# A change to a kernel

A Trainium2 kernel in raw Bass. Each change is traced through the code before it is run; then its result is given, and at the end why.

## The inputs

From the reference program:

~~~python
kernel_name = 'mk_adj_preln_d1_adj_r2_bc9330'
_drawn_inputs = setup_inputs
def setup_inputs(seed: int=0):
    np.random.seed(seed)
    _w = jnp.asarray
    def _rec_inputs():
        import jax
        import jax.numpy as jnp
        _gk = jax.random.key(seed)
        x = -0.0002928 + 1 * jax.random.normal(jax.random.fold_in(_gk, 1), (64, 128, 256), jnp.float32)
        _a = jax.random.bernoulli(jax.random.fold_in(_gk, 2), 0.125, (64, 128, 128))
        adj = _a.astype(jnp.int32)
        return (x, adj)
    x, adj = _rec_inputs()
    def _L0_gnn_setup():
        import jax, jax.numpy as jnp
        import numpy as np
        L = 3
        D = 256
        B, N = (8, 512)
        EPS = 1e-05
        def layernorm(x, gamma, beta):
            mu = jnp.mean(x, axis=-1, keepdims=True)
            var = jnp.var(x, axis=-1, keepdims=True)
            return (x - mu) * jax.lax.rsqrt(var + EPS) * gamma + beta
        key = jax.random.key(seed)
        ks = jax.random.split(key, 12)
        s = 1.0 / np.sqrt(D)
        node_features = jax.random.normal(ks[0], (B, N, D), dtype=jnp.float32)
        adjacency_matrix = jax.random.randint(ks[1], (B, N, N), 0, 2, dtype=jnp.int32)
        return {'node_features': node_features, 'adjacency_matrix': adjacency_matrix, 'attn_w': jax.random.normal(ks[2], (L, 2 * D), dtype=jnp.float32) * (1.0 / np.sqrt(2 * D)), 'attn_b': jax.random.normal(ks[3], (L,), dtype=jnp.float32) * 0.01, 'W1': jax.random.normal(ks[4], (L, D, 4 * D), dtype=jnp.float32) * s, 'b1': jnp.zeros((L, 4 * D), dtype=jnp.float32), 'W2': jax.random.normal(ks[5], (L, 4 * D, D), dtype=jnp.float32) * (1.0 / np.sqrt(4 * D)), 'b2': jnp.zeros((L, D), dtype=jnp.float32), 'g1': jnp.ones((L, D), dtype=jnp.float32), 'beta1': jnp.zeros((L, D), dtype=jnp.float32), 'g2': jnp.ones((L, D), dtype=jnp.float32), 'beta2': jnp.zeros((L, D), dtype=jnp.float32)}
    _L0_gnn_all = _L0_gnn_setup()
    _L0_gnn_in = {k: v for k, v in _L0_gnn_all.items() if k in ('attn_w', 'attn_b', 'W1', 'b1', 'W2', 'b2', 'g1', 'beta1', 'g2', 'beta2')}
    del _L0_gnn_all
    return {'x': x, 'adj': adj, 'L0_gnn_attn_w': _L0_gnn_in['attn_w'], 'L0_gnn_attn_b': _L0_gnn_in['attn_b'], 'L0_gnn_W1': _L0_gnn_in['W1'], 'L0_gnn_b1': _L0_gnn_in['b1'], 'L0_gnn_W2': _L0_gnn_in['W2'], 'L0_gnn_b2': _L0_gnn_in['b2'], 'L0_gnn_g1': _L0_gnn_in['g1'], 'L0_gnn_beta1': _L0_gnn_in['beta1'], 'L0_gnn_g2': _L0_gnn_in['g2'], 'L0_gnn_beta2': _L0_gnn_in['beta2']}
def setup_inputs(seed=0):
    import zlib
    import numpy as np
    out = dict(_drawn_inputs(seed))
    spreads = {'L0_gnn_b1': (0.0, 0.1),
     'L0_gnn_b2': (0.0, 0.1),
     'L0_gnn_g1': (1.0, 0.2),
     'L0_gnn_beta1': (0.0, 0.1),
     'L0_gnn_g2': (1.0, 0.2),
     'L0_gnn_beta2': (0.0, 0.1)}
    factors = {'L0_gnn_attn_b': 64.0}
    for name, (base, spread) in spreads.items():
        noise = np.random.default_rng([zlib.crc32(name.encode()), seed]).standard_normal(out[name].shape)
        drawn = base * np.exp(spread * noise) if base else spread * noise
        out[name] = jnp.asarray(drawn.astype(out[name].dtype))
    for name, factor in factors.items():
        out[name] = (out[name] * factor).astype(out[name].dtype)
    return out
~~~

## The kernel

This version passes the check below. Parts that the changes do not touch are left out, as marked.

~~~python
from contextlib import ExitStack
import concourse.bass as bass
from concourse import mybir
from concourse.alu_op_type import AluOpType as ALU
ACT = mybir.ActivationFunctionType
AX_X = mybir.AxisListType.X
F32 = mybir.dt.float32
F32R = mybir.dt.float32r
BF16 = mybir.dt.bfloat16
I32 = mybir.dt.int32
P = 128
GPI = 4
TOK = GPI * P
EPS = 1e-5
SLOPE = 0.2
BIG = 3.0e38
LAG = 2
def gnn_kernel(nc, x, adj, attn_w, attn_b, W1, b1, W2, b2, g1, beta1, g2, beta2, out):
    B, N, D = x.shape
    L, _, HID = W1.shape
    assert N == P and D % P == 0 and HID % P == 0 and B % GPI == 0
    ITEMS = B // GPI
    KD = D // P
    KH = HID // P
    BANKS = GPI * D // 512
    PER = GPI // BANKS
    STEPS = L * ITEMS
    assert KH % 4 == 0 and ITEMS % 2 == 0 and BANKS == 2 and KD == 2 and GPI * P == 512
    with ExitStack() as ctx:
        def sb(name, shape, dt=F32):
            return ctx.enter_context(nc.sbuf_tensor(name, shape, dt))
        def ps(name, shape):
            return ctx.enter_context(nc.psum_tensor(name, shape, F32))
        def sem(name):
            return ctx.enter_context(nc.semaphore(name))
        xs = sb("xs", [P, ITEMS, GPI, D])
        masked = sb("masked", [P, ITEMS, GPI, P], BF16)
        sij = sb("sij", [P, ITEMS, 2 * GPI])
        W1hi = sb("W1hi", [P, KD, HID], F32R)
        W1lo = sb("W1lo", [P, KD, HID], F32R)
        W2hi = sb("W2hi", [P, KH, D], F32R)
        W2lo = sb("W2lo", [P, KH, D], F32R)
        W1raw = sb("W1raw", [P, KD, HID])
        W2raw = sb("W2raw", [P, KH, D])
        aw = sb("aw", [P, L, 2, D])
# ... lines 46 to 59 stand in the diff
        eT = sb("eT", [P, GPI, P])
        tmax = sb("tmax", [P, GPI])
        negm = sb("negm", [P, GPI])
        den = sb("den", [P, GPI])
# ... lines 64 to 98 stand in the diff
        in_bn = sem("in_bn")
        in_mv = sem("in_mv")
        in_rs = sem("in_rs")
        in_nmr = sem("in_nmr")
# ... lines 103 to 109 stand in the diff
        t_ready = sem("t_ready")
        max_steps = sem("max_steps")
        exp_done = sem("exp_done")
        et_ready = sem("et_ready")
        et_copied = sem("et_copied")
        rden_ready = sem("rden_ready")
        agg_ready = sem("agg_ready")
        r_done = sem("r_done")
        bn1 = sem("bn1")
        mv1_done = sem("mv1_done")
# ... lines 120 to 127 stand in the diff
        w2_done = sem("w2_done")
        bn2 = sem("bn2")
        mv2_done = sem("mv2_done")
        f_free = sem("f_free")
        rs2_steps = sem("rs2_steps")
        x_done = sem("x_done")
        o_ready = sem("o_ready")
# ... lines 135 to 146 stand in the diff
                    body(l, 2 * j + head, 1)
                    body(l, 2 * j + head + 1, 0)
                for i in range(tail, ITEMS):
                    body(l, i, i % 2)
        def at(l, i, off):
            n = l * ITEMS + i + off
            if isinstance(n, int) and not 0 <= n < STEPS:
                return None
            return n
        def group(l, i, off):
            if isinstance(i, int):
                return (i + off) % ITEMS
# ... lines 159 to 212 stand in the diff
            nc.gpsimd.memset(ident[:, :], 0.0).then_inc(s_id, 1)
            nc.gpsimd.memset(mhalf[:, :], -0.5).then_inc(s_id, 1)
            nc.gpsimd.memset(epsc[:, :], EPS).then_inc(s_id, 1)
            pool.wait_ge(s_id, 3)
            nc.gpsimd.affine_select(out=ident[:, :], in_=ident[:, :], compare_op=ALU.not_equal, fill=1.0,
                                    base=0, pattern=[[-1, P]], channel_multiplier=1).then_inc(s_id, 1)
            def rstd(n, mv, mv_done, ve, rs, steps_sem):
                pool.wait_ge(mv_done, GPI * (n + 1))
                nc.gpsimd.tensor_tensor(ve[:, :], mv[:, :, 1], epsc[:, :], ALU.add).then_inc(steps_sem, 1)
                pool.wait_ge(steps_sem, 2 * n + 1)
                nc.gpsimd.tensor_tensor(rs[:, :], ve[:, :], mhalf[:, :], ALU.pow).then_inc(steps_sem, 1)
            def split_w1(l, c):
                cols = slice(c * P, (c + 1) * P)
                if l:
                    pool.wait_ge(u_ready, KH * (ITEMS * l - 1) + c + 1)
                nc.gpsimd.tensor_copy(W1hi[:, :, cols], W1raw[:, :, cols]).then_inc(w_hi, 1)
                pool.wait_ge(w_hi, 2 * (KH * l + c) + 1)
                nc.gpsimd.tensor_tensor(W1lo[:, :, cols], W1raw[:, :, cols], W1hi[:, :, cols].bitcast(F32),
                                        ALU.subtract).then_inc(w1_ready, 1)
            def split_w2(l, c):
                if l:
                    pool.wait_ge(w2_done, KH * (ITEMS * l - 1) + c + 1)
                nc.gpsimd.tensor_copy(W2hi[:, c, :], W2raw[:, c, :]).then_inc(w_hi, 1)
                pool.wait_ge(w_hi, 2 * (KH * l + c) + 2)
                nc.gpsimd.tensor_tensor(W2lo[:, c, :], W2raw[:, c, :], W2hi[:, c, :].bitcast(F32),
                                        ALU.subtract).then_inc(w2_ready, 1)
            def split_layer(l):
                pool.wait_ge(s_w1raw, 16 * (l + 1))
                pool.wait_ge(s_w2raw, 16 * (l + 1))
# ... lines 242 to 284 stand in the diff
                after(act, rden_ready, n)
                for q in range(GPI):
                    nc.scalar.activation(e[:, q, :], t[:, q, :], ACT.Exp, bias=negm[:, q:q + 1],
                                         accum_out=den[:, q:q + 1]).then_inc(exp_done, 1)
            def copy_eT(n):
# ... lines 290 to 301 stand in the diff
                after(act, glo_ready, m - 1)
                nc.scalar.activation(G[:, c % 2, :], U[:, c % 2, :], ACT.Gelu, bias=b1c[:, l, c:c + 1]).then_inc(gelu_done, 1)
# ... lines 304 to 320 stand in the diff
        @block.vector
# ... lines 322 to 385 stand in the diff
                for q in range(GPI):
                    nc.vector.scalar_tensor_tensor(
                        out=t[:, q, :], in0=T[:, 0, q * P:(q + 1) * P], scalar=ssc[:, p, q:q + 1],
                        in1=masked[:, g, q, :], op0=ALU.add, op1=ALU.add).then_inc(t_ready, 1)
                dve.wait_ge(t_ready, GPI * (n + 1))
                nc.vector.scalar_tensor_tensor(out=t[:, :, :], in0=t[:, :, :], scalar=SLOPE, in1=t[:, :, :],
                                               op0=ALU.mult, op1=ALU.max).then_inc(max_steps, 1)
                dve.wait_ge(max_steps, 3 * n + 1)
                nc.vector.tensor_reduce(tmax[:, :], t[:, :, :], AX_X, ALU.max).then_inc(max_steps, 1)
                dve.wait_ge(max_steps, 3 * n + 2)
                nc.vector.tensor_scalar(negm[:, :], tmax[:, :], -1.0, None, ALU.mult).then_inc(max_steps, 1)
            def reciprocal(n):
                dve.wait_ge(exp_done, GPI * (n + 1))
                nc.vector.reciprocal(rden[:, :], den[:, :]).then_inc(rden_ready, 1)
            def residual(n, g):
                dve.wait_ge(rden_ready, n + 1)
                after(dve, ht_psum, KD * n)
                for q in range(GPI):
                    dve.wait_ge(agg_ready, BANKS * n + q // PER + 1)
                    nc.vector.scalar_tensor_tensor(
                        out=r[:, q, :], in0=T[:, q // PER, (q % PER) * D:(q % PER + 1) * D],
                        scalar=rden[:, q:q + 1], in1=xs[:, g, q, :], op0=ALU.mult, op1=ALU.add).then_inc(r_done, 1)
            def statistics1(n):
                for q in range(GPI):
                    dve.wait_ge(r_done, GPI * n + q + 1)
                    nc.vector.bn_stats(st1[:, q, :], r[:, q, :]).then_inc(bn1, 1)
            def aggregate1(n):
                for q in range(GPI):
                    nc.vector.bn_aggr(mv1[:, q, :], st1[:, q, :]).then_inc(mv1_done, 1)
            def normalise1(n):
                dve.wait_ge(rs1_steps, 2 * n + 2)
                for q in range(GPI):
                    nc.vector.tensor_scalar(r[:, q, :], r[:, q, :], mv1[:, q, 0:1], rs1[:, q:q + 1],
                                            ALU.subtract, ALU.mult).then_inc(n1_done, 1)
# ... lines 420 to 431 stand in the diff
                after(dve, w2_done, m - 3)
                nc.vector.tensor_tensor(Glo[c % 4][:, :], G[:, c % 2, :], Ghi[c % 4][:, :].bitcast(F32),
                                        ALU.subtract).then_inc(glo_ready, 1)
            def f_of(p, q):
                return F[:, p, q // PER, (q % PER) * D:(q % PER + 1) * D]
            def statistics2(n, p):
                dve.wait_ge(w2_done, KH * (n + 1))
                for q in range(GPI):
                    nc.vector.bn_stats(st2[:, q, :], f_of(p, q)).then_inc(bn2, 1)
            def aggregate2(n):
                for q in range(GPI):
                    nc.vector.bn_aggr(mv2[:, q, :], st2[:, q, :]).then_inc(mv2_done, 1)
            def centre2(n, g, p, l):
                for q in range(GPI):
                    dve.wait_ge(mv2_done, GPI * n + q + 1)
                    nc.vector.scalar_tensor_tensor(out=xs[:, g, q, :], in0=f_of(p, q), scalar=mv2[:, q, 0:1],
                                                   in1=g2r[:, l, :], op0=ALU.subtract, op1=ALU.mult).then_inc(f_free, 1)
            def finish2(n, g, l):
                dve.wait_ge(rs2_steps, 2 * n + 2)
                for q in range(GPI):
# ... lines 452 to 509 stand in the diff
            dve.wait_ge(bn2, GPI * STEPS)
            aggregate2(last)
            centre2(last, ITEMS - 1, last % 2, L - 1)
            finish2(last, ITEMS - 1, L - 1)
        @block.tensor
# ... lines 515 to 528 stand in the diff
            def aggregate(n, g):
                pe.wait_ge(et_copied, n + 1)
                pe.wait_ge(t_ready, GPI * (n + 1))
                for q in range(GPI):
                    last = nc.tensor.matmul(T[:, q // PER, (q % PER) * D:(q % PER + 1) * D], eT[:, q, :],
                                            xs[:, g, q, :], start=True, stop=True, skip_group_check=True)
                    if q % PER == PER - 1:
                        last.then_inc(agg_ready, 1)
            def transpose_h(n):
                pe.wait_ge(n1_done, GPI * (n + 1))
                for k in range(KD):
                    for q in range(GPI):
                        last = nc.tensor.transpose(T[:, k, q * P:(q + 1) * P], r[:, q, k * P:(k + 1) * P], ident[:, :])
                    last.then_inc(ht_psum, 1)
            def w1(n, p, l, c, first):
                m = KH * n + c
# ... lines 545 to 551 stand in the diff
                for at_, (w, h, k) in enumerate(pairs):
                    last = nc.tensor.matmul(U[:, c % 2, :], w[:, k, cols], h[:, k, :],
                                            start=(at_ == 0), stop=(at_ == len(pairs) - 1))
# ... lines 555 to 571 stand in the diff
                    pe.wait_ge(w2_ready, KH * l + c + 1)
                pe.wait_ge(gelu_done, 2 * m + 2)
                pe.wait_ge(glo_ready, m + 1)
                for q in range(GPI):
                    toks = slice(q * P, (q + 1) * P)
                    dst = F[:, p, q // PER, (q % PER) * D:(q % PER + 1) * D]
                    for g, w in ((Ghi[c % 4], W2hi), (Ghi[c % 4], W2lo), (Glo[c % 4], W2hi)):
                        last = nc.tensor.matmul(dst, g[:, toks], w[:, c, :], start=False, stop=(c == KH - 1),
# ... lines 580 to 586 stand in the diff
            transpose_h(0)
            sj_rows(1, 1)
            def body(l, i, p):
                n, nxt, far, prev = at(l, i, 0), at(l, i, 1), at(l, i, 2), at(l, i, -1)
                first = isinstance(i, int) and i == 0
                for c in range(KH):
                    w1(n, p, l, c, first)
                    if c < LAG:
                        if prev is not None:
# ... lines 596 to 611 stand in the diff
                w2(STEPS - 1, (STEPS - 1) % 2, L - 1, c, False)
_INS = ['x', 'adj', 'L0_gnn_attn_w', 'L0_gnn_attn_b', 'L0_gnn_W1', 'L0_gnn_b1', 'L0_gnn_W2', 'L0_gnn_b2',
        'L0_gnn_g1', 'L0_gnn_beta1', 'L0_gnn_g2', 'L0_gnn_beta2']
_OUTS = [((64, 128, 256), 'float32')]
def kernel(**inputs):
    import numpy as _np
    import concourse.bacc as _bacc
    from concourse import mybir as _mybir
    from concourse.bass_utils import run_bass_kernel_spmd as _run
    nc = _bacc.Bacc("TRN2", target_bir_lowering=False, num_devices=1)
    arrays, args = {}, []
    for name in _INS:
        a = _np.ascontiguousarray(inputs[name])
        arrays[f"in_{name}_dram"] = a
        args.append(nc.dram_tensor(f"in_{name}_dram", a.shape, _mybir.dt.from_np(a.dtype), kind="ExternalInput").ap())
    for i, (shape, dtype) in enumerate(_OUTS):
        dt = _mybir.dt.from_np(_np.dtype(dtype))
# ... lines 629 to 632 left out
~~~

## The check

Each version is built for the chip and then run in the instruction-level simulator with its race detector on. The run must end, and the outputs must be finite and agree with the reference within bounds. A version can fail by a data race, a semaphore race, a deadlock, NaN or inf, wrong values, a read of memory that it has not written, or a refusal by the build. The simulator fills memory that was never written with NaN and refuses most reads of bytes that still belong to an earlier tile.

## Change 1, to the kernel above

~~~diff
--- before.py
+++ after.py
@@ -46,14 +46,13 @@
         ab = sb("ab", [P, L])
         g2r = sb("g2r", [P, L, D])
         be2r = sb("be2r", [P, L, D])
-        b2s = sb("b2s", [P, L, D], F32R)
         b1c = sb("b1c", [P, L, KH])
         g1c = sb("g1c", [P, L, KD])
         be1c = sb("be1c", [P, L, KD])
+        b2c = sb("b2c", [P, L, KD])
         ident = sb("ident", [P, P])
-        identr = sb("identr", [P, P], F32R)
-        ones = sb("ones", [P, P], F32R)
-        xin = sb("xin", [P, 2, GPI, D])
+        xin = sb("xin", [P, GPI, D])
+        adjin = sb("adjin", [P, GPI, P], I32)
         ssc = sb("ssc", [P, 2, 2 * GPI])
         t = sb("t", [P, GPI, P])
         e = sb("e", [P, GPI, P])
@@ -64,35 +63,40 @@
         rden = sb("rden", [P, GPI])
         r = sb("r", [P, GPI, D])
         hT = sb("hT", [P, KD, TOK])
+        hTb = sb("hTb", [P, KD, TOK])
         Hhi = [sb(f"Hhi{b}", [P, KD, TOK], F32R) for b in range(2)]
         Hlo = [sb(f"Hlo{b}", [P, KD, TOK], F32R) for b in range(2)]
         G = sb("G", [P, 2, TOK])
         Ghi = [sb(f"Ghi{b}", [P, TOK], F32R) for b in range(4)]
         Glo = [sb(f"Glo{b}", [P, TOK], F32R) for b in range(4)]
         junk = sb("junk", [P, 2, D], BF16)
+        st0 = sb("st0", [P, GPI, 6])
         st1 = sb("st1", [P, GPI, 6])
         st2 = sb("st2", [P, GPI, 6])
+        mv0 = sb("mv0", [P, GPI, 2])
         mv1 = sb("mv1", [P, GPI, 2])
         mv2 = sb("mv2", [P, GPI, 2])
+        ve0 = sb("ve0", [P, GPI])
         ve1 = sb("ve1", [P, GPI])
         ve2 = sb("ve2", [P, GPI])
+        rs0 = sb("rs0", [P, GPI])
         rs1 = sb("rs1", [P, GPI])
         rs2 = sb("rs2", [P, GPI])
-        nmr = sb("nmr", [P, 2, GPI])
+        nmr = sb("nmr", [P, GPI])
         mhalf = sb("mhalf", [P, GPI])
         epsc = sb("epsc", [P, GPI])
         U = ps("U", [P, 2, 512])
         F = ps("F", [P, 2, BANKS, 512])
         T = ps("T", [P, 2, 512])
         s_const = sem("s_const")
+        s_const2 = sem("s_const2")
         s_w1raw = sem("s_w1raw")
         s_w2raw = sem("s_w2raw")
-        s_xin = [sem(f"s_xin{b}") for b in range(2)]
-        s_adj = [sem(f"s_adj{b}") for b in range(2)]
+        s_xin = sem("s_xin")
+        s_adj = sem("s_adj")
         s_out = sem("s_out")
         s_id = sem("s_id")
-        s_prep = sem("s_prep")
-        s_b2z = sem("s_b2z")
+        s_b2 = sem("s_b2")
         w1_ready = sem("w1_ready")
         w2_ready = sem("w2_ready")
         w_hi = sem("w_hi")
@@ -103,7 +107,9 @@
         x0_done = sem("x0_done")
         mask_done = sem("mask_done")
         mask_ready = sem("mask_ready")
+        dots0_done = sem("dots0_done")
         dots_done = sem("dots_done")
+        s0_ready = sem("s0_ready")
         s_ready = sem("s_ready")
         s_copied = sem("s_copied")
         sjb_ready = sem("sjb_ready")
@@ -120,8 +126,9 @@
         rs1_steps = sem("rs1_steps")
         n1_done = sem("n1_done")
         ht_psum = sem("ht_psum")
-        ht_full = sem("ht_full")
-        h_split = sem("h_split")
+        h_act = sem("h_act")
+        h_lo = sem("h_lo")
+        f_open = sem("f_open")
         u_ready = sem("u_ready")
         gelu_done = sem("gelu_done")
         glo_ready = sem("glo_ready")
@@ -135,12 +142,11 @@
         x_g = x.rearrange("(i q) n d -> i n q d", q=GPI)
         out_g = out.rearrange("(i q) n d -> i n q d", q=GPI)
         adj_g = adj.rearrange("(i q) n m -> i n q m", q=GPI)
-        adjin = [e[:, :, :].bitcast(I32), eT[:, :, :].bitcast(I32)]
-        CONSTS = 9
+        CONSTS = 6
         def steps(engine, body):
             for l in range(L):
                 head = 3 if l == 0 else 1
-                tail = ITEMS - 1 if l < L - 1 else ITEMS - 3
+                tail = ITEMS - 3 if l in (0, L - 1) else ITEMS - 1
                 for i in range(head):
                     body(l, i, i % 2)
                 with engine.Fori(0, (tail - head) // 2) as j:
@@ -159,54 +165,50 @@
             return i + off if off < 2 else (i + off) % ITEMS
         def layer(l, i, off):
             return (l * ITEMS + i + off) // ITEMS if isinstance(i, int) else l
+        def has_features(l, i):
+            return l == 0 and (not isinstance(i, int) or i + 3 < ITEMS)
         def after(engine, semaphore, value):
             if not isinstance(value, int) or value > 0:
                 engine.wait_ge(semaphore, value)
         block = ctx.enter_context(nc.Block())
         @block.sync
         def _(sp):
+            def load(n):
+                if not (isinstance(n, int) and n == 0):
+                    sp.wait_ge(x0_done, GPI * n)
+                    sp.wait_ge(mask_done, n)
+                sp.dma_start(xin[:, :, :], x_g[n, :, :, :]).then_inc(s_xin, 16)
+                sp.dma_start(adjin[:, :, :], adj_g[n, :, :, :]).then_inc(s_adj, 16)
+            load(0)
             sp.dma_start(aw[:, :, :, :].rearrange("p l a d -> p (l a d)"),
                          attn_w.rearrange("l a -> (l a)").partition_broadcast(P)).then_inc(s_const, 16)
             sp.dma_start(ab[:, :], attn_b.partition_broadcast(P)).then_inc(s_const, 16)
-            def load(j, b):
-                if not (isinstance(j, int) and j == 0):
-                    sp.wait_ge(x0_done, GPI * (2 * j + b - 1))
-                    sp.wait_ge(mask_done, 2 * j + b - 1)
-                sp.dma_start(xin[:, b, :, :], x_g[2 * j + b, :, :, :]).then_inc(s_xin[b], 16)
-                sp.dma_start(adjin[b], adj_g[2 * j + b, :, :, :]).then_inc(s_adj[b], 16)
-            load(0, 0)
-            load(0, 1)
+            for dst, src in ((g1c, g1), (be1c, beta1), (b2c, b2), (b1c, b1)):
+                sp.dma_start(dst[:, :, :], src.rearrange("l (k p) -> p l k", p=P),
+                             allow_slow_non_contiguous=True).then_inc(s_const, 16)
+            load(1)
             sp.dma_start(W1raw[:, :, :], W1[0].rearrange("(k p) f -> p k f", p=P)).then_inc(s_w1raw, 16)
             sp.dma_start(W2raw[:, :, :], W2[0].rearrange("(c p) d -> p c d", p=P)).then_inc(s_w2raw, 16)
-            for row in (0, 32):
-                sp.dma_start(r[row:row + 1, 0:L, :], b2.unsqueeze(0)).then_inc(s_const, 16)
-            sp.dma_start(g2r[:, :, :].rearrange("p l d -> p (l d)"),
-                         g2.rearrange("l d -> (l d)").partition_broadcast(P)).then_inc(s_const, 16)
-            sp.dma_start(be2r[:, :, :].rearrange("p l d -> p (l d)"),
-                         beta2.rearrange("l d -> (l d)").partition_broadcast(P)).then_inc(s_const, 16)
-            sp.dma_start(b1c[:, :, :], b1.rearrange("l (c p) -> p l c", p=P), allow_slow_non_contiguous=True).then_inc(s_const, 16)
-            sp.dma_start(g1c[:, :, :], g1.rearrange("l (k p) -> p l k", p=P), allow_slow_non_contiguous=True).then_inc(s_const, 16)
-            sp.dma_start(be1c[:, :, :], beta1.rearrange("l (k p) -> p l k", p=P), allow_slow_non_contiguous=True).then_inc(s_const, 16)
-            with sp.Fori(1, ITEMS // 2) as j:
-                load(j, 0)
-                load(j, 1)
-            for l in range(1, L):
+            for dst, src in ((g2r, g2), (be2r, beta2)):
+                sp.dma_start(dst[:, :, :].rearrange("p l d -> p (l d)"),
+                             src.rearrange("l d -> (l d)").partition_broadcast(P)).then_inc(s_const2, 16)
+            with sp.Fori(2, ITEMS) as n:
+                load(n)
+            def load_weights(l):
                 sp.wait_ge(w1_ready, KH * l)
                 sp.wait_ge(w2_ready, KH * l)
                 sp.dma_start(W1raw[:, :, :], W1[l].rearrange("(k p) f -> p k f", p=P)).then_inc(s_w1raw, 16)
                 sp.dma_start(W2raw[:, :, :], W2[l].rearrange("(c p) d -> p c d", p=P)).then_inc(s_w2raw, 16)
+            for l in range(1, L):
+                load_weights(l)
             sp.wait_ge(x0_done, GPI * ITEMS)
-            for b in range(2):
-                sp.dma_start(xin[:, b, :, :], x_g[b, :, :, :]).then_inc(s_xin[b], 16)
-            def store(j, b):
-                sp.wait_ge(o_ready, 2 * j + b + 1)
-                sp.dma_start(out_g[2 * j + b, :, :, :], xs[:, 2 * j + b, :, :]).then_inc(s_out, 16)
-            with sp.Fori(0, ITEMS // 2 - 1) as j:
-                for b in range(2):
-                    store(j, b)
-                    sp.dma_start(xin[:, b, :, :], x_g[2 * j + b + 2, :, :, :]).then_inc(s_xin[b], 16)
-            store(ITEMS // 2 - 1, 0)
-            store(ITEMS // 2 - 1, 1)
+            sp.dma_start(xin[:, :, :], x_g[0, :, :, :]).then_inc(s_xin, 16)
+            with sp.Fori(0, ITEMS - 1) as g:
+                sp.wait_ge(o_ready, g + 1)
+                sp.dma_start(xin[:, :, :], x_g[g + 1, :, :, :]).then_inc(s_xin, 16)
+                sp.dma_start(out_g[g, :, :, :], xs[:, g, :, :]).then_inc(s_out, 16)
+            sp.wait_ge(o_ready, ITEMS)
+            sp.dma_start(out_g[ITEMS - 1, :, :, :], xs[:, ITEMS - 1, :, :]).then_inc(s_out, 16)
             sp.wait_ge(s_out, 16 * ITEMS)
         @block.gpsimd
         def _(pool):
@@ -242,43 +244,36 @@
                 for c in range(KH):
                     split_w1(l, c)
                     split_w2(l, c)
-            def input_rstd(j, b):
-                if not (isinstance(j, int) and j == 0):
-                    pool.wait_ge(x0_done, GPI * (2 * j + b - 1))
-                rstd(2 * j + b, (mv1, mv2)[b], in_mv, (ve1, ve2)[b], (rs1, rs2)[b], in_rs)
-            input_rstd(0, 0)
-            input_rstd(0, 1)
-            with pool.Fori(1, ITEMS // 2) as j:
-                input_rstd(j, 0)
-                input_rstd(j, 1)
+            rstd(0, mv0, in_mv, ve0, rs0, in_rs)
+            rstd(1, mv0, in_mv, ve0, rs0, in_rs)
+            rstd(0, mv1, mv1_done, ve1, rs1, rs1_steps)
+            rstd(2, mv0, in_mv, ve0, rs0, in_rs)
             split_layer(0)
-            rstd(0, mv1, mv1_done, ve1, rs1, rs1_steps)
-            def output(n, g, p):
+            def output(n, g):
                 pool.wait_ge(x_done, GPI * (n + 1))
-                pool.wait_ge(s_xin[p], 16 * (ITEMS // 2) + 8 * (g + 2 - p))
-                nc.gpsimd.tensor_tensor(xs[:, g, :, :], xs[:, g, :, :], xin[:, p, :, :], ALU.add).then_inc(o_ready, 1)
+                pool.wait_ge(s_xin, 16 * (ITEMS + g + 1))
+                nc.gpsimd.tensor_tensor(xs[:, g, :, :], xs[:, g, :, :], xin[:, :, :], ALU.add).then_inc(o_ready, 1)
             def body(l, i, p):
+                if has_features(l, i):
+                    rstd(i + 3, mv0, in_mv, ve0, rs0, in_rs)
                 if at(l, i, 1) is not None:
                     rstd(at(l, i, 1), mv1, mv1_done, ve1, rs1, rs1_steps)
                 if at(l, i, -1) is not None:
                     rstd(at(l, i, -1), mv2, mv2_done, ve2, rs2, rs2_steps)
                     if layer(l, i, -1) == L - 1:
-                        output(at(l, i, -1), group(l, i, -1), 1 - p)
+                        output(at(l, i, -1), group(l, i, -1))
                 if isinstance(i, int) and i == ITEMS - 1 and l < L - 1:
                     split_layer(l + 1)
             steps(pool, body)
             rstd(STEPS - 1, mv2, mv2_done, ve2, rs2, rs2_steps)
-            output(STEPS - 1, ITEMS - 1, (STEPS - 1) % 2)
+            output(STEPS - 1, ITEMS - 1)
         @block.scalar
         def _(act):
-            def features(i, b):
-                act.wait_ge(in_nmr, i + 1)
-                for q in range(GPI):
-                    nc.scalar.activation(xs[:, i, q, :], xin[:, b, q, :], ACT.Relu, bias=nmr[:, b, q:q + 1],
-                                         scale=(rs1, rs2)[b][:, q:q + 1]).then_inc(x0_done, 1)
-            with act.Fori(0, ITEMS // 2) as j:
-                features(2 * j, 0)
-                features(2 * j + 1, 1)
+            def features(n):
+                act.wait_ge(in_nmr, n + 1)
+                for q in range(GPI):
+                    nc.scalar.activation(xs[:, n, q, :], xin[:, q, :], ACT.Relu, bias=nmr[:, q:q + 1],
+                                         scale=rs0[:, q:q + 1]).then_inc(x0_done, 1)
             def exps(n):
                 act.wait_ge(max_steps, 3 * (n + 1))
                 after(act, et_ready, n)
@@ -290,12 +285,15 @@
                 act.wait_ge(et_ready, n + 1)
                 after(act, agg_ready, BANKS * n)
                 nc.scalar.copy(eT[:, :, :], T[:, 1, :].rearrange("p (q j) -> p q j", q=GPI)).then_inc(et_copied, 1)
-            def affine_h(n, l):
-                after(act, h_split, 2 * KD * n)
+            def affine_h(n, l, p):
+                after(act, h_lo, KD * n)
+                after(act, u_ready, KH * (n - 1))
+                after(act, f_open, n)
                 for k in range(KD):
                     act.wait_ge(ht_psum, KD * n + k + 1)
-                    nc.scalar.activation(hT[:, k, :], T[:, k, :], ACT.Identity, bias=be1c[:, l, k:k + 1],
-                                         scale=g1c[:, l, k:k + 1]).then_inc(ht_full, 1)
+                    for dst, bias in ((hT, be1c), (Hhi[p], be1c), (hTb, b2c)):
+                        nc.scalar.activation(dst[:, k, :], T[:, k, :], ACT.Identity, bias=bias[:, l, k:k + 1],
+                                             scale=g1c[:, l, k:k + 1]).then_inc(h_act, 1)
             def gelu(n, l, c):
                 m = KH * n + c
                 act.wait_ge(u_ready, m + 1)
@@ -304,17 +302,23 @@
                 after(act, w2_done, m - 3)
                 nc.scalar.activation(Ghi[c % 4][:, :], U[:, c % 2, :], ACT.Gelu, bias=b1c[:, l, c:c + 1]).then_inc(gelu_done, 1)
             act.wait_ge(s_const, 16 * CONSTS)
+            act.wait_ge(s_b2, 1)
+            features(0)
             exps(0)
+            features(1)
             copy_eT(0)
-            affine_h(0, 0)
+            features(2)
+            affine_h(0, 0, 0)
             exps(1)
             def body(l, i, p):
                 for c in range(KH):
                     gelu(at(l, i, 0), l, c)
-                    if c == 0 and at(l, i, 1) is not None:
+                    if c == 1 and at(l, i, 1) is not None:
                         copy_eT(at(l, i, 1))
+                    if c == 4 and has_features(l, i):
+                        features(i + 3)
                     if c == 5 and at(l, i, 1) is not None:
-                        affine_h(at(l, i, 1), layer(l, i, 1))
+                        affine_h(at(l, i, 1), layer(l, i, 1), 1 - p)
                     if c == 7 and at(l, i, 2) is not None:
                         exps(at(l, i, 2))
             steps(act, body)
@@ -322,64 +326,56 @@
         def _(dve):
             dve.wait_ge(s_id, 4)
             dve.wait_ge(s_const, 16 * CONSTS)
-            nc.vector.tensor_copy(identr[:, :], ident[:, :]).then_inc(s_prep, 1)
-            nc.vector.tensor_scalar(ones[:, :], ident[:, :], 0.0, 1.0, ALU.mult, ALU.add).then_inc(s_prep, 1)
-            nc.vector.tensor_scalar(b2s[:, :, :], aw[:, :, 0, :], 0.0, 0.0, ALU.mult, ALU.mult).then_inc(s_prep, 1)
-            dve.wait_ge(s_prep, 3)
-            for row in (0, 32):
-                nc.vector.tensor_copy(b2s[row:row + 1, :, :], r[row:row + 1, 0:L, :]).then_inc(s_prep, 1)
-            dve.wait_ge(s_prep, 5)
-            nc.vector.tensor_tensor(b2s[32:33, :, :], r[32:33, 0:L, :], b2s[32:33, :, :].bitcast(F32),
-                                    ALU.subtract).then_inc(s_prep, 1)
-            def dots(m, g, l):
-                for a in range(2):
-                    for q in range(GPI):
-                        if a * GPI + q >= 2:
-                            dve.wait_ge(dots_done, 2 * GPI * m + a * GPI + q - 1)
-                        nc.vector.scalar_tensor_tensor(
-                            out=junk[:, q % 2, :], in0=xs[:, g, q, :], scalar=1.0, in1=aw[:, l, a, :], op0=ALU.mult,
-                            op1=ALU.mult, accum_out=sij[:, g, a * GPI + q:a * GPI + q + 1]).then_inc(dots_done, 1)
-                dve.wait_ge(dots_done, 2 * GPI * (m + 1))
-                nc.vector.tensor_scalar(sij[:, g, 0:GPI], sij[:, g, 0:GPI], ab[:, l:l + 1], None,
-                                        ALU.add).then_inc(s_ready, 1)
-            def statistics(i, j, b):
-                dve.wait_ge(s_xin[b], 16 * (j + 1))
-                for q in range(GPI):
-                    nc.vector.bn_stats((st1, st2)[b][:, q, :], xin[:, b, q, :]).then_inc(in_bn, 1)
-                dve.wait_ge(s_adj[b], 16 * (j + 1))
-                dve.wait_ge(in_bn, GPI * (i + 1))
+            nc.vector.tensor_tensor(b2c[:, :, :], b2c[:, :, :], be1c[:, :, :], ALU.add).then_inc(s_b2, 1)
+            def dots(m, g, l, a, done, ready):
+                for q in range(GPI):
+                    if a * GPI + q >= 2:
+                        dve.wait_ge(done, 2 * GPI * m + a * GPI + q - 1)
+                    nc.vector.scalar_tensor_tensor(
+                        out=junk[:, q % 2, :], in0=xs[:, g, q, :], scalar=1.0, in1=aw[:, l, a, :], op0=ALU.mult,
+                        op1=ALU.mult, accum_out=sij[:, g, a * GPI + q:a * GPI + q + 1]).then_inc(done, 1)
+                if a == 1:
+                    dve.wait_ge(done, 2 * GPI * (m + 1))
+                    nc.vector.tensor_scalar(sij[:, g, 0:GPI], sij[:, g, 0:GPI], ab[:, l:l + 1], None,
+                                            ALU.add).then_inc(ready, 1)
+            def statistics0(n):
+                dve.wait_ge(s_xin, 16 * (n + 1))
+                for q in range(GPI):
+                    nc.vector.bn_stats(st0[:, q, :], xin[:, q, :]).then_inc(in_bn, 1)
+            def aggregate0(n):
+                for q in range(GPI):
+                    nc.vector.bn_aggr(mv0[:, q, :], st0[:, q, :]).then_inc(in_mv, 1)
+            def minus_mean(n):
+                dve.wait_ge(in_rs, 2 * n + 2)
+                nc.vector.scalar_tensor_tensor(out=nmr[:, :], in0=mv0[:, :, 0], scalar=-1.0, in1=rs0[:, :],
+                                               op0=ALU.mult, op1=ALU.mult).then_inc(in_nmr, 1)
+            def mask(n):
+                dve.wait_ge(s_adj, 16 * (n + 1))
                 nc.vector.scalar_tensor_tensor(
-                    out=masked[:, i, :, :], in0=adjin[b], scalar=-1.0,
+                    out=masked[:, n, :, :], in0=adjin[:, :, :], scalar=-1.0,
                     in1=ident[:, :].unsqueeze(1).broadcast_to([P, GPI, P]), op0=ALU.mult,
                     op1=ALU.is_ge).then_inc(mask_done, 1)
-                for q in range(GPI):
-                    nc.vector.bn_aggr((mv1, mv2)[b][:, q, :], (st1, st2)[b][:, q, :]).then_inc(in_mv, 1)
-            def minus_mean(i, b):
-                dve.wait_ge(mask_done, i + 1)
-                nc.vector.tensor_scalar(masked[:, i, :, :], masked[:, i, :, :], -BIG, None, ALU.mult).then_inc(mask_ready, 1)
-                dve.wait_ge(in_rs, 2 * i + 2)
-                nc.vector.scalar_tensor_tensor(out=nmr[:, b, :], in0=(mv1, mv2)[b][:, :, 0], scalar=-1.0,
-                                               in1=(rs1, rs2)[b][:, :],
-                                               op0=ALU.mult, op1=ALU.mult).then_inc(in_nmr, 1)
-            def input_dots(i):
-                dve.wait_ge(x0_done, GPI * (i + 1))
-                dots(i, i, 0)
-            statistics(0, 0, 0)
-            minus_mean(0, 0)
-            with dve.Fori(0, ITEMS // 2 - 1) as j:
-                for b in range(2):
-                    i = 2 * j + b
-                    statistics(i + 1, j + b, 1 - b)
-                    input_dots(i)
-                    minus_mean(i + 1, 1 - b)
-            statistics(ITEMS - 1, ITEMS // 2 - 1, 1)
-            input_dots(ITEMS - 2)
-            minus_mean(ITEMS - 1, 1)
-            input_dots(ITEMS - 1)
-            def copy_s(n, g, p):
-                dve.wait_ge(s_ready, n + 1)
+            def scale_mask(n):
+                dve.wait_ge(mask_done, n + 1)
+                nc.vector.tensor_scalar(masked[:, n, :, :], masked[:, n, :, :], -BIG, None, ALU.mult).then_inc(mask_ready, 1)
+            def features(n):
+                statistics0(n)
+                dve.wait_ge(in_bn, GPI * (n + 1))
+                aggregate0(n)
+                mask(n)
+                minus_mean(n)
+                scale_mask(n)
+            def first_dots(n, a):
+                if a == 0:
+                    dve.wait_ge(x0_done, GPI * (n + 1))
+                dots(n, n, 0, a, dots0_done, s0_ready)
+            def copy_s(n, g, p, l):
+                if l == 0:
+                    dve.wait_ge(s0_ready, n + 1)
+                else:
+                    dve.wait_ge(s_ready, n - ITEMS + 1)
                 after(dve, t_ready, GPI * (n - 1))
-                nc.vector.tensor_copy(ssc[:, p, :], sij[:, g, :]).then_inc(s_copied, 1)
+                nc.vector.tensor_scalar(ssc[:, p, :], sij[:, g, :], 1.0, None, ALU.mult).then_inc(s_copied, 1)
             def scores(n, g, p):
                 dve.wait_ge(sjb_ready, n + 1)
                 after(dve, exp_done, GPI * n)
@@ -420,12 +416,9 @@
             def split_h(n, p):
                 after(dve, u_ready, KH * (n - 1))
                 for k in range(KD):
-                    dve.wait_ge(ht_full, KD * n + k + 1)
-                    nc.vector.tensor_copy(Hhi[p][:, k, :], hT[:, k, :]).then_inc(h_split, 1)
-                for k in range(KD):
-                    dve.wait_ge(h_split, 2 * KD * n + k + 1)
+                    dve.wait_ge(h_act, 3 * (KD * n + k) + 2)
                     nc.vector.tensor_tensor(Hlo[p][:, k, :], hT[:, k, :], Hhi[p][:, k, :].bitcast(F32),
-                                            ALU.subtract).then_inc(h_split, 1)
+                                            ALU.subtract).then_inc(h_lo, 1)
             def split_g(n, c):
                 m = KH * n + c
                 dve.wait_ge(gelu_done, 2 * m + 2)
@@ -452,58 +445,89 @@
                     dve.wait_ge(f_free, GPI * n + q + 1)
                     nc.vector.scalar_tensor_tensor(out=xs[:, g, q, :], in0=xs[:, g, q, :], scalar=rs2[:, q:q + 1],
                                                    in1=be2r[:, l, :], op0=ALU.mult, op1=ALU.add).then_inc(x_done, 1)
-            def next_dots(n, g, l):
+            def next_dots(n, g, l, a):
                 if l + 1 < L:
                     dve.wait_ge(x_done, GPI * (n + 1))
-                    dots(n + ITEMS, g, l + 1)
-            copy_s(0, 0, 0)
+                    dots(n, g, l + 1, a, dots_done, s_ready)
+            features(0)
+            first_dots(0, 0)
+            first_dots(0, 1)
+            copy_s(0, 0, 0, 0)
             scores(0, 0, 0)
+            features(1)
             reciprocal(0)
             residual(0, 0)
             statistics1(0)
             dve.wait_ge(bn1, GPI)
             aggregate1(0)
+            first_dots(1, 0)
+            first_dots(1, 1)
+            copy_s(1, 1, 1, 0)
             normalise1(0)
+            features(2)
             split_h(0, 0)
-            copy_s(1, 1, 1)
             scores(1, 1, 1)
+            dve.wait_ge(s_const2, 16 * 2)
             def body(l, i, p):
                 n, nxt, far, prev = at(l, i, 0), at(l, i, 1), at(l, i, 2), at(l, i, -1)
+                feat = i + 3 if has_features(l, i) else None
+                first_far = l == 0 and (not isinstance(i, int) or i + 2 < ITEMS)
                 for c in range(KH):
+                    if c == 2 and feat is not None:
+                        dve.wait_ge(in_bn, GPI * (feat + 1))
                     if c == 3 and nxt is not None:
                         dve.wait_ge(bn1, GPI * (nxt + 1))
                     if c == 4 and prev is not None:
                         dve.wait_ge(bn2, GPI * (prev + 1))
                     split_g(n, c)
-                    if c == 3 and nxt is not None:
-                        aggregate1(nxt)
-                    if c == 4 and prev is not None:
-                        aggregate2(prev)
-                    if c == 0 and nxt is not None:
-                        reciprocal(nxt)
-                    if c == 1 and nxt is not None:
-                        residual(nxt, group(l, i, 1))
-                    if c == 2 and nxt is not None:
-                        statistics1(nxt)
-                    if c == 3 and prev is not None:
-                        statistics2(prev, 1 - p)
+                    if c == 0:
+                        if nxt is not None:
+                            reciprocal(nxt)
+                        if first_far:
+                            first_dots(far, 0)
+                    if c == 1 and feat is not None:
+                        statistics0(feat)
+                    if c == 2:
+                        if feat is not None:
+                            aggregate0(feat)
+                        if nxt is not None:
+                            residual(nxt, group(l, i, 1))
+                            statistics1(nxt)
+                    if c == 3:
+                        if nxt is not None:
+                            aggregate1(nxt)
+                        if prev is not None:
+                            statistics2(prev, 1 - p)
+                        if feat is not None:
+                            minus_mean(feat)
                     if c == 4:
+                        if prev is not None:
+                            aggregate2(prev)
                         if nxt is not None:
                             normalise1(nxt)
                         if prev is not None:
                             centre2(prev, group(l, i, -1), 1 - p, layer(l, i, -1))
-                    if c == 5 and prev is not None:
-                        finish2(prev, group(l, i, -1), layer(l, i, -1))
+                        if first_far:
+                            first_dots(far, 1)
+                    if c == 5:
+                        if far is not None:
+                            copy_s(far, group(l, i, 2), p, 0 if first_far else 1)
+                        if prev is not None:
+                            finish2(prev, group(l, i, -1), layer(l, i, -1))
+                        if feat is not None:
+                            mask(feat)
                     if c == 6:
                         if nxt is not None:
                             split_h(nxt, 1 - p)
-                        if far is not None:
-                            copy_s(far, group(l, i, 2), p)
+                        if feat is not None:
+                            scale_mask(feat)
+                        if prev is not None:
+                            next_dots(prev, group(l, i, -1), layer(l, i, -1), 0)
                     if c == 7:
-                        if prev is not None:
-                            next_dots(prev, group(l, i, -1), layer(l, i, -1))
                         if far is not None:
                             scores(far, group(l, i, 2), p)
+                        if prev is not None:
+                            next_dots(prev, group(l, i, -1), layer(l, i, -1), 1)
             steps(dve, body)
             last = STEPS - 1
             statistics2(last, last % 2)
@@ -515,14 +539,14 @@
         def _(pe):
             def sj_rows(n, p):
                 pe.wait_ge(s_copied, n + 1)
-                after(pe, ht_full, KD * (n - 1) + 1)
+                after(pe, h_act, 3 * KD * (n - 1) + 3)
                 for q in range(GPI):
                     last = nc.tensor.transpose(T[:, 0, q * P:(q + 1) * P],
                                                ssc[:, p, GPI + q:GPI + q + 1].to_broadcast([P, P]), ident[:, :])
                 last.then_inc(sjb_ready, 1)
             def transpose_e(n):
                 pe.wait_ge(exp_done, GPI * (n + 1))
-                after(pe, ht_full, KD * n)
+                after(pe, h_act, 3 * KD * n)
                 for q in range(GPI):
                     last = nc.tensor.transpose(T[:, 1, q * P:(q + 1) * P], e[:, q, :], ident[:, :])
                 last.then_inc(et_ready, 1)
@@ -545,7 +569,8 @@
                 if first:
                     pe.wait_ge(w1_ready, KH * l + c + 1)
                 if c == 0:
-                    pe.wait_ge(h_split, 2 * KD * (n + 1))
+                    pe.wait_ge(h_act, 3 * KD * (n + 1))
+                    pe.wait_ge(h_lo, KD * (n + 1))
                 after(pe, gelu_done, 2 * (m - 1))
                 cols = slice(c * P, (c + 1) * P)
                 pairs = [(w, h, k) for w, h in ((W1hi, Hhi[p]), (W1hi, Hlo[p]), (W1lo, Hhi[p])) for k in range(KD)]
@@ -555,17 +580,13 @@
                 last.then_inc(u_ready, 1)
             def open_f(n, p):
                 after(pe, f_free, GPI * (n - 1))
-                for bank in range(BANKS):
-                    nc.tensor.matmul(F[:, p, bank, :].rearrange("p (a d) -> p a d", a=PER), ones[:, :],
-                                     b2s[:, layer_of[0], :].unsqueeze(1).broadcast_to([P, PER, D]),
-                                     start=True, stop=False, skip_group_check=True)
                 for q in range(GPI):
                     for k in range(KD):
-                        for h in (Hhi[p], Hlo[p]):
-                            c0 = (q % PER) * D + k * P
-                            nc.tensor.matmul(F[:, p, q // PER, c0:c0 + P], h[:, k, q * P:(q + 1) * P], identr[:, :],
-                                             start=False, stop=False, skip_group_check=True)
-            layer_of = [0]
+                        c0 = (q % PER) * D + k * P
+                        last = nc.tensor.matmul(F[:, p, q // PER, c0:c0 + P], hTb[:, k, q * P:(q + 1) * P], ident[:, :],
+                                                is_transpose=True, start=(q % PER == 0 and k == 0), stop=False,
+                                                skip_group_check=True)
+                last.then_inc(f_open, 1)
             def w2(n, p, l, c, first):
                 m = KH * n + c
                 if first:
@@ -580,7 +601,6 @@
                                                 skip_group_check=True)
                 last.then_inc(w2_done, 1)
             pe.wait_ge(s_id, 4)
-            pe.wait_ge(s_prep, 6)
             sj_rows(0, 0)
             transpose_e(0)
             aggregate(0, 0)
@@ -596,16 +616,15 @@
                             w2(prev, 1 - p, layer(l, i, -1), KH - LAG + c, False)
                     else:
                         if c == LAG:
-                            layer_of[0] = l
                             open_f(n, p)
                         w2(n, p, l, c - LAG, first)
-                    if c == 0 and nxt is not None:
+                    if c == 1 and nxt is not None:
                         transpose_e(nxt)
-                    if c == 1 and nxt is not None:
+                    if c == 2 and nxt is not None:
                         aggregate(nxt, group(l, i, 1))
                     if c == 5 and nxt is not None:
                         transpose_h(nxt)
-                    if c == 7 and far is not None:
+                    if c == 6 and far is not None:
                         sj_rows(far, p)
             steps(pe, body)
             for c in range(KH - LAG, KH):
~~~

### Trace

1. Diff, in order.
 - Buffers: `b2s`, `identr`, `ones` go. `b2c`, `adjin`, `hTb`, `st0`, `mv0`, `ve0`, `rs0` come. `xin` and `nmr` lose one of two slots.
 - Semaphores: `s_const2`, `s_b2`, `dots0_done`, `s0_ready`, `h_act`, `h_lo`, `f_open` come. `s_prep`, `s_b2z`, `ht_full`, `h_split` go. `s_xin`, `s_adj` become single. `CONSTS` is 6.
 - `steps`: `tail` is `ITEMS - 3` for l in (0, L-1).
 - SP: serial loads through one buffer, then reloads and stores.
 - Pool: input `rstd` on `mv0`, spread over the layer-0 bodies.
 - ACT: `features(n)` interleaved; `affine_h` writes `hT`, `Hhi`, `hTb`.
 - DVE: features, masks and first dots move into the bodies; dots split in halves.
 - PE: `open_f` becomes eight fp32 transposes of `hTb`; `transpose_e`, `aggregate`, `sj_rows` change place.

2. Space. Gone: 3072 + 512 + 512 + 4096 bytes and a little. Added: 2048 + 4096 + about 200. The total falls. PSUM is unchanged: U, F, T take 2 + 4 + 2 = 8 banks.

3. `steps`, ITEMS = 16. Layer 0: head 3, tail 13, five trips give i = 3..12, then 13, 14, 15. Layer 1: head 1, tail 15, i = 1..14, then 15. Layer 2: head 1, tail 13, i = 1..12, then 13..15. Every i occurs once, and odd i has p = 1. `has_features` gives 3, 4, 5, then 6..15, and none at i = 13. With the prologue's 0, 1, 2 that is all 16. `first_far` covers far = 2..15, and at i = 14 (far 16) it is false. Symbolic i never needs a None.

4. SP loads. Does `load(1)` block something needed first? Before it come `load(0)` and six `s_const` DMAs (aw, ab, four columns), which equals CONSTS. `load(1)` waits `x0_done` 4 and `mask_done` 1; these need only item 0 and constants. W1raw and W2raw follow without waits, then `g2r`/`be2r` on `s_const2`, awaited as 32 by DVE before the bodies. Two DMAs on one semaphore are dangerous only at intermediate counts, as the Trainium skill's DMA page warns; here totals are awaited.

5. Single `s_xin`. `load(n)` waits `x0_done >= 4n`, which follows the completion of load n-1, so no two loads are in flight. `s_adj` is held likewise by `mask_done`. Reload: `x0_done` 64, value 17*16; `output` g waits 16*(17+g), and the next load waits `o_ready` g+1. Counts agree through g = 15.

6. Overwrites of `st0`, `mv0`, `rs0`, `nmr`. `statistics0(n)` waits `s_xin` 16(n+1), which lies behind ACT's `features(n-1)`. That read of `nmr` and `rs0` lies behind `minus_mean(n-1)` and Pool's rstd n-1. So one wait orders all four. Pool's `rs0` write follows `in_mv` of item n, later still.
 RAW: `in_bn` is awaited before `aggregate0` (prologue, and body c == 2); `in_rs` before `minus_mean`.

7. Prologue deadlock?
 - DVE features(0) needs Pool rstd(0). `first_dots(0,0)` needs ACT features(0), which needs `s_b2` = 1, issued first on DVE.
 - scores(0) needs PE `sj_rows(0,0)`. features(1) needs load(1), whose conditions are met.
 - `residual(0)` needs `aggregate(0)`, hence ACT `copy_eT(0)` after features(1), whose `in_nmr` 2 is already issued.
 - `normalise1(0)` needs Pool's third rstd, fed by `aggregate1(0)`. features(2) needs load(2): `x0_done` 8, `mask_done` 2.
 - `split_h(0)` needs `affine_h(0)` after features(2). scores(1) needs `sj_rows(1,1)`, `h_act` 3. `exps(1)` comes last.
 Each wait points backwards.

8. Body n, feat = n+3. DVE c1 stats need load(n+3): `x0_done` 4(n+3) and `mask_done` n+3, from body n-1 (c4 on ACT, c5 on DVE), or the prologue for n = 0. Pool's order feat (fed c2), nxt (c3), prev (c4) matches DVE's. `minus_mean` at c3 precedes ACT's `features` after gelu 4.
 PE c2 `aggregate` waits ACT's `copy_eT` after gelu 1; DVE's `residual` at c2 follows split_g 2, whose `w1` was issued before. PE c5 `transpose_h` needs c4 `normalise1`. PE c6 `sj_rows` needs `copy_s` (c5) and `h_act` 6*nxt+3, from ACT c5; `w1` and `w2` of c6 precede it. No cycle. Body 12 (feat 15) is alike; bodies 13..15 drop features.

9. `scores` reads `masked` with no wait on `mask_ready`. Is the write complete? `scale_mask(far)` precedes `copy_s(far)` on DVE, which the Trainium skill calls strict FIFO. scores waits `sjb_ready`, which PE raises after `s_copied`, an increment at completion of the later `copy_s`. This holds for items 0, 1, 2 and for feat (c6, used one body later).

10. `junk` and dots. Both streams share `junk`. `first_dots(far,0)` leaves q = 2, 3 unawaited at c0; its second half at c4 waits 8m+3, 8m+4, and so on, ending with a full wait of 8(m+1). `next_dots` starts at c6, after that, and fills up at c7. The streams never interleave with writes pending. `dots_done` now counts from step 0, and `copy_s` waits `n - ITEMS + 1`; far 16 needs `s_ready` 1, made in body 1.

11. `affine_h` counts. Per k there are three increments: hT, Hhi, hTb. `split_h` waits 3(2n+k)+2, after Hhi; `sj_rows` waits 6(n-1)+3, all bank-0 reads; `transpose_e` waits 6n; `w1` waits 6(n+1) and `h_lo` 2(n+1).
 WAR: hT by `h_lo` 2n; `Hhi[p]` by `u_ready` 8(n-1), all w1 of n-2, and `open_f` no longer reads it; `hTb` by `f_open` n, one increment per step.

12. `open_f`. Does it read `hTb` before it is written? `w1` c 0 on the same queue waited `h_act` 6(n+1). Does `start` wipe a neighbour? It is true only at q = 0 and q = 2, k = 0, the first write in each bank; the other three find clear bits and overwrite. The skill's PSUM page says an fp32 transpose does set the bits, unlike narrow ones, so `w2` with `start=False` accumulates. Bank reuse waits `f_free` 4(n-1).
 Values: `b2c` = b2 + beta1, so hTb = g1*z + beta1 + b2, the residual plus bias that the removed matmuls formed. The operands are fp32 in SBUF, the output fp32.

13. Removed waits. `s_prep` guarded only removed tensors, and PE keeps `s_id` 4. `e`, `eT` and `r` no longer hold inputs, so no aliasing remains. `rs1`, `mv1`, `rs2` serve one stream each.

14. Forecast: no fault found. The riskiest new access is the transpose into F followed by accumulation, closed by `start=(q % PER == 0 and k == 0)` and fp32 operands; next is the single `xin`, closed by `sp.wait_ge(x0_done, GPI * n)`. Remaining doubt lies in builder rules for `is_transpose=True` in an open group. The check should pass.

Verdict before the run: it passes the check (chance of passing: 87 in 100).

### Result

The version passed the check.

## Why change 1 passed

A near version deadlocked:

~~~text
DeadlockException: Deadlock detected!
simulate(): machine quiescent with 49 timeline(s) still parked — deadlock:
  core 0 I-196: parked on SemWait { wait: SyncWait { sync_type: semaphore, id: 113, ant_name: Some("in_mv"), wait_mode: sem_ge_imm, wait_value: Some(12), wait_reg: None }, receive_overhead_ns: 35 }
  core 0 I-2219: parked on SemWait { wait: SyncWait { sync_type: semaphore, id: 135, ant_name: Some("rs1_steps"), wait_mode: sem_ge_imm, wait_value: Some(2), wait_reg: None }, receive_overhead_ns: 7 }
[cut]
~~~

From that version to this one:

~~~diff
--- before.py
+++ after.py
@@ -247,7 +247,7 @@
             rstd(0, mv0, in_mv, ve0, rs0, in_rs)
             rstd(1, mv0, in_mv, ve0, rs0, in_rs)
+            rstd(0, mv1, mv1_done, ve1, rs1, rs1_steps)
+            rstd(2, mv0, in_mv, ve0, rs0, in_rs)
             split_layer(0)
-            rstd(2, mv0, in_mv, ve0, rs0, in_rs)
-            rstd(0, mv1, mv1_done, ve1, rs1, rs1_steps)
             def output(n, g):
                 pool.wait_ge(x_done, GPI * (n + 1))
@@ -309,6 +309,6 @@
             copy_eT(0)
             features(2)
+            affine_h(0, 0, 0)
             exps(1)
-            affine_h(0, 0, 0)
             def body(l, i, p):
                 for c in range(KH):
@@ -376,5 +376,5 @@
                     dve.wait_ge(s_ready, n - ITEMS + 1)
                 after(dve, t_ready, GPI * (n - 1))
-                nc.vector.tensor_copy(ssc[:, p, :], sij[:, g, :]).then_inc(s_copied, 1)
+                nc.vector.tensor_scalar(ssc[:, p, :], sij[:, g, :], 1.0, None, ALU.mult).then_inc(s_copied, 1)
             def scores(n, g, p):
                 dve.wait_ge(sjb_ready, n + 1)
~~~

The tightest place is the prologue's order across in-order queues. DVE runs `aggregate1(0)`, then `normalise1(0)`, which waits `rs1_steps` 2·0+2 = 2, and only then `features(2)`, whose `aggregate0(2)` brings `in_mv` to 4·3 = 12. Pool must therefore issue `rstd(0, mv1, mv1_done, ve1, rs1, rs1_steps)` before `rstd(2, mv0, in_mv, ve0, rs0, in_rs)`, and in this version it does.

The near version has these two lines swapped, and both behind `split_layer(0)`, which waits only for the two weight loads and its own steps and so does not take part in the cycle. Its message shows one instruction parked on `in_mv` 12 and one on `rs1_steps` 2. In the code the first value fits only Pool's `rstd(2, ...)`, the second only DVE's `normalise1(0)`; each holds back the other's producer. The rule, from the code with the message: a queue stops at its first unmet wait, so a producer behind that wait is never issued.

The ACT hunk guards a second cycle. With `exps(1)` before `affine_h(0, 0, 0)`, ACT waits `max_steps` 6 from `scores(1, 1, 1)`, which stands behind `split_h(0, 0)`, which needs `affine_h`'s `h_act` 2. In the near version ACT likely stopped earlier, in `features(2)`, so that cycle alone was not run. The third hunk changes the instruction in `copy_s` but no wait and no increment, so it has no part in the deadlock.

On a chip. No chip run of this version is shown, and a pass in the simulator leaves that open.

The trace in hindsight. The forecast was right. Step 7 decided it: it walked the DVE prologue and found that `normalise1(0)` needs "Pool's third rstd, fed by `aggregate1(0)`", that `split_h(0)` needs `affine_h(0)` after features(2), and that `exps(1)` comes last. Those are the two orders that the near version breaks, although step 14 named the transpose into F as the riskiest access instead.

The result settles step 14's doubt whether the build accepts `is_transpose=True` with `start` set on the first transpose of each bank, and that the check's values agree. No step rested on a left-out line for its verdict.

To carry over. When a change interleaves a serial pre-pass with the main pipeline's prologue, list each engine's prologue in issue order and check that every producer is issued ahead of any wait on its queue that depends on it, both on Pool and on ACT here.
